# A change to a kernel

A Trainium2 kernel in raw Bass. Each change is traced through the code before it is run; then its result is given, and at the end why.

## The inputs

From the reference program:

~~~python
kernel_name = 'mk_adj_ffn_d1_adj_256_29fe9d'
_drawn_inputs = setup_inputs
def setup_inputs(seed: int = 0):
    np.random.seed(seed)
    _w = jnp.asarray
    def _rec_inputs():
        import jax
        import jax.numpy as jnp
        _gk = jax.random.key(seed)
        x = -0.0005207 + 1.001 * jax.random.normal(jax.random.fold_in(_gk, 1), (8192, 256), jnp.float32)
        _a = jax.random.bernoulli(jax.random.fold_in(_gk, 2), 0.000488281, (8192, 8192))
        adj = _a.astype(jnp.int32)
        return x, adj
    x, adj = _rec_inputs()
    def _L0_gnn_setup():
        import jax, jax.numpy as jnp
        import numpy as np
        ALPHA = 0.2
        MASK_VAL = -9000000000000000.0
        key = jax.random.key(seed)
        k1, k2, k3, k4 = jax.random.split(key, 4)
        N, Fin, Fout = (8192, 256, 256)
        h = jax.random.normal(k1, (N, Fin), dtype=jnp.float32)
        adj = jax.random.randint(k2, (N, N), 0, 2, dtype=jnp.int32)
        W = jax.random.normal(k3, (Fin, Fout), dtype=jnp.float32) * 0.06
        a = jax.random.normal(k4, (2 * Fout, 1), dtype=jnp.float32) * 0.06
        return {'h': h, 'adj': adj, 'W': W, 'a': a}
    _L0_gnn_all = _L0_gnn_setup()
    _L0_gnn_in = {k: v for k, v in _L0_gnn_all.items() if k in ('W', 'a', )}
    del _L0_gnn_all
    def _L0_ffn_setup():
        import jax, jax.numpy as jnp
        import numpy as np
        B, K, D = (512, 16, 256)
        E = 32
        H = int(D * 0.25)
        key = jax.random.key(seed)
        ks = jax.random.split(key, 7)
        d_rs = D ** (-0.5)
        h_rs = H ** (-0.5)
        x = jax.random.normal(ks[0], (B, K, D), dtype=jnp.float32)
        router_w = jax.random.uniform(ks[1], (E, D), jnp.float32, -d_rs, d_rs)
        router_b = jax.random.uniform(ks[2], (E,), jnp.float32, -d_rs, d_rs)
        W1 = jax.random.uniform(ks[3], (E, D, H), jnp.float32, -h_rs, h_rs)
        b1 = jax.random.uniform(ks[4], (E, H), jnp.float32, -h_rs, h_rs)
        W2 = jax.random.uniform(ks[5], (E, H, D), jnp.float32, -d_rs, d_rs)
        b2 = jax.random.uniform(ks[6], (E, D), jnp.float32, -d_rs, d_rs)
        return {'x': x, 'router_w': router_w, 'router_b': router_b, 'W1': W1, 'b1': b1, 'W2': W2, 'b2': b2}
    _L0_ffn_all = _L0_ffn_setup()
    _L0_ffn_in = {k: v for k, v in _L0_ffn_all.items() if k in ('router_w', 'router_b', 'W1', 'b1', 'W2', 'b2', )}
    del _L0_ffn_all
    return {
        "x": x,
        "adj": adj,
        "L0_gnn_W": _L0_gnn_in["W"],
        "L0_gnn_a": _L0_gnn_in["a"],
        "L0_ffn_router_w": _L0_ffn_in["router_w"],
        "L0_ffn_router_b": _L0_ffn_in["router_b"],
        "L0_ffn_W1": _L0_ffn_in["W1"],
        "L0_ffn_b1": _L0_ffn_in["b1"],
        "L0_ffn_W2": _L0_ffn_in["W2"],
        "L0_ffn_b2": _L0_ffn_in["b2"],
    }
def setup_inputs(seed=0):
    import zlib
    import numpy as np
    out = dict(_drawn_inputs(seed))
    spreads = {}
    factors = {'L0_ffn_b1': 6.415}
    for name, (base, spread) in spreads.items():
        noise = np.random.default_rng([zlib.crc32(name.encode()), seed]).standard_normal(out[name].shape)
        drawn = base * np.exp(spread * noise) if base else spread * noise
        out[name] = jnp.asarray(drawn.astype(out[name].dtype))
    for name, factor in factors.items():
        out[name] = (out[name] * factor).astype(out[name].dtype)
    return out
~~~

## The kernel

This version passes the check below. Parts that the changes do not touch are left out, as marked.

~~~python
import concourse.bass as bass
from concourse import mybir
from collections import namedtuple
from contextlib import ExitStack
P = 128
D = 256
DH = D // P
E = 32
H = 64
ROW = 260
# ... lines 11 to 18 stand in the diff
EPS = 1e-5
# ... lines 20 to 26 stand in the diff
    ALU, ACT, AX = mybir.AluOpType, mybir.ActivationFunctionType, mybir.AxisListType
    N = x.shape[0]
    NS = N // P
    LAG = NS // GROUP
    C = N // Q
    WORDS = C // KEPT
    CAND = Q * TOP * KEPT
# ... lines 34 to 40 stand in the diff
            return ctx.enter_context(nc.sbuf_tensor(name, shape, dt))
        def ps(name, shape, dt=f32):
            return ctx.enter_context(nc.psum_tensor(name, shape, dt))
        def sem(name):
            return ctx.enter_context(nc.semaphore(name))
        ident = sb("ident", [P, P])
        ones_f = sb("ones_f", [P, P])
        ones_b = sb("ones_b", [P, P], bf16)
        before = sb("before", [P, P], bf16)
# ... lines 50 to 53 left out
        direction = sb("direction", [P, E])
# ... lines 55 to 60 stand in the diff
        w_aug = sb("w_aug", [P, DH, D + 2])
# ... lines 62 to 81 left out
        s1 = sb("s1", [P, NS])
# ... lines 83 to 88 left out
        bits = sb("bits", [P, Q * TOP, KEPT], i32)
        code = sb("code", [P, CAND])
        key = sb("key", [P, CAND])
# ... lines 92 to 104 stand in the diff
        mx = sb("mx", [P, 1])
        nmx = sb("nmx", [P, 1])
# ... lines 107 to 114 stand in the diff
        ex = sb("ex", [P, D])
# ... lines 116 to 147 left out
        flagc = sb("flagc", [P, 2])
        flag_i = sb("flag_i", [1, 2], i32)
# ... lines 150 to 158 left out
        psP = ps("psP", [P, 512])
        psW = [ps(f"psW{i}", [P, 512]) for i in range(2)]
        psO = [ps(f"psO{i}", [P, 512]) for i in range(2)]
        psT = ps("psT", [P, 512])
        psL = ps("psL", [P, 512])
        psC = ps("psC", [P, 512])
# ... lines 165 to 169 left out
        consts = sem("consts")
        v_const = sem("v_const")
# ... lines 172 to 181 left out
        v_wh = sem("v_wh")
# ... lines 183 to 187 left out
        v_top = sem("v_top")
# ... lines 189 to 199 stand in the diff
        pe_o = sem("pe_o")
# ... lines 201 to 210 left out
        sc_out = [sem(f"sc_out{i}") for i in range(2)]
        v_flag = sem("v_flag")
        pe_flag = sem("pe_flag")
# ... lines 214 to 232 left out
        y_out = [sem(f"y_out{i}") for i in range(2)]
# ... lines 234 to 240 stand in the diff
                for par in range(2):
                    step(i * 2 + par, par, i, i * 2 + par > 0, i * 2 + par + 1 < LAG)
            pair(0)
            if LAG > 4:
                with eng.Fori(1, LAG // 2 - 1) as i:
                    for par in range(2):
                        step(i * 2 + par, par, i, True, True)
# ... lines 248 to 254 stand in the diff
                for u in range(u0, u1):
# ... lines 256 to 270 left out
        DV_A = 7
# ... lines 272 to 276 left out
        TAIL = 3
# ... lines 278 to 304 left out
        def _(sp):
# ... lines 306 to 344 left out
            def step(u, par, do):
                if do.ahead:
                    load_strip(u + LAG + 1)
                if do.load:
                    load_x(u - 1, 1 - par)
# ... lines 350 to 356 stand in the diff
                def dense(t, par):
# ... lines 358 to 363 left out
                    with sp.Fori(0, NS) as b:
                        sp.wait_ge(d_v, t * DV_STRIP + NS * DV_A + 2 + b * 2 + 1)
                        sp.nop(nofuse=True)
                        sp.dma_start(G[0][:, 0, :], table[bass.ds(b * P, P), :]).then_inc(d_wh, 16)
                        sp.wait_ge(d_wh, (t * NS + b) * 16 + 16)
                        sp.nop(nofuse=True)
                    sp.wait_ge(v_post, (t + NS) * VP + 3)
# ... lines 371 to 379 stand in the diff
            sp.nop(nofuse=True)
            sp.wait_ge(pad_out, 16 * 20)
# ... lines 382 to 390 stand in the diff
                sp.wait_ge(v_y, b + 1)
                sp.nop(nofuse=True)
                sp.dma_start(xb[r][:, :], region[bass.ds(row, P), :]).then_inc(xb_in[r], 16)
            blocks_loop(sp, [(load_block, 0)])
        @block.gpsimd
        def _(pool):
# ... lines 397 to 399 left out
            pool.memset(minus_half[:, :], -0.5).then_inc(consts, 1)
            pool.wait_ge(consts, 4)
            pool.nop(nofuse=True)
            pool.affine_select(out=ident[:, :], in_=ident[:, :], compare_op=ALU.not_equal, fill=1.0, base=0,
# ... lines 404 to 409 stand in the diff
                      allow_small_or_imprecise_dtypes=True).then_inc(consts, 1)
            for tile, at, step_odd in ((region_base, 0, SPAN - 1), (direction, 1, -2),
                                       (first_block, 0, SPAN - P), (pad_shift, 0, 1 - P)):
                by_pair = SPAN if tile in (region_base, first_block) else 0
                pool.iota(tile[:, :], [[by_pair, E // 2], [step_odd, 2]], base=at, channel_multiplier=0,
                          allow_small_or_imprecise_dtypes=True).then_inc(consts, 1)
# ... lines 416 to 421 left out
            for par in range(2):
                pool.dma_start(table[N:N + 1, par * (ROW // 2):(par + 1) * (ROW // 2)],
                               pad_row[0:1, 0:ROW // 2]).then_inc(tab_out[par], 16)
            def inverse_stds(g):
                pool.wait_ge(v_var, g + 1)
# ... lines 427 to 436 stand in the diff
            def group(g, par, i, behind, ahead):
                if ahead:
                    inverse_stds(g + 1)
                pool.wait_ge(v_wh, g * GROUP + GROUP + 2)
                pool.nop(nofuse=True)
                pool.dma_start(table[bass.ds(g * GROUP * P, GROUP * P), :].rearrange("(r p) d -> p r d", p=P),
                               table_rows_sb[par][:, :, :]).then_inc(tab_out[par], 16)
            groups(pool, group)
# ... lines 445 to 452 stand in the diff
            pool.nop(nofuse=True)
            pool.wait_ge(tab_out[1], 16 + 8 * LAG)
# ... lines 455 to 457 left out
            def gather(par, k0, k1, done):
                for k in range(k0, k1):
                    pool.indirect_dma_start(
# ... lines 461 to 475 stand in the diff
                pool.wait_ge(pe_o, u + 1)
# ... lines 477 to 481 left out
            def scatter(w, par):
                pool.wait_ge(v_place, w * VE + VE + VE)
                pool.nop(nofuse=True)
                pool.indirect_dma_start(
# ... lines 486 to 494 stand in the diff
                if do.fetch:
                    gather_waits(u + 1, 1 - par)
                    gather(1 - par, 0, 2, gat)
# ... lines 498 to 511 stand in the diff
# ... lines 512 to 535 left out
        def _(act):
# ... lines 537 to 572 left out
            def transposes2(w):
                act.wait_ge(pe_t2, w + 1)
                act.wait_ge(pe_lg, w + 1)
                act.activation(xT2[:, :, :].rearrange("p h n -> p (h n)"), psT[:, 0:D], ACT.Copy).then_inc(a_x2, 1)
# ... lines 577 to 585 stand in the diff
                    attention_sum(u - 2, par)
                if do.ahead:
                    signs(u + LAG + 1, 1 - par, 1)
                if do.post:
                    elu_exp(u - 2)
                if do.ahead:
                    signs(u + LAG + 1, 1 - par, 2)
                    signs(u + LAG + 1, 1 - par, 3)
                if do.post:
                    transposes2(u - 2)
# ... lines 596 to 602 stand in the diff
                    with act.Fori(0, NS) as b:
                        act.wait_ge(d_v, t * DV_STRIP + NS * DV_A + 2 + b * 2 + 1)
                        act.activation(diag[:, 1, :], scores[:, bass.ds(b * P, P)], ACT.Exp, bias=nmx[:, 0:1],
                                       accum_out=dsum[:, bass.ds(b, 1)]).then_inc(d_a, 1)
# ... lines 607 to 632 left out
        def _(v):
# ... lines 634 to 644 left out
            v.memset(pen[:, :], 0.0)
            v.memset(mean_sb[:, :], 0.0)
# ... lines 647 to 654 stand in the diff
# ... lines 655 to 698 left out
            def decode_second(t):
                at = t * VD
                v.wait_ge(v_dec, at + 6)
                v.nop(nofuse=True)
                v.max(key16[:, TOP:K], key2[:, :]).then_inc(v_dec, 1)
            def decode_keep(t):
# ... lines 705 to 728 stand in the diff
                    v.nop(nofuse=True)
                v.bn_stats(st[:, r, :], xg[par][:, r, :]).then_inc(v_st, 1)
            def group_variances(g):
                v.wait_ge(v_st, g * 2 * GROUP + GROUP)
# ... lines 733 to 749 left out
            def prepare(g, par, i, behind, ahead):
                next_i = i if par == 0 else i + 1
                for r in range(GROUP):
# ... lines 753 to 760 left out
                    if behind and r == 3:
# ... lines 762 to 771 stand in the diff
                            search(g, par, r // 2 - 1)
# ... lines 773 to 783 left out
                v.wait_ge(v_wh, g * GROUP + GROUP + 2)
                v.tensor_copy(s2[:, bass.ds(g * GROUP, GROUP)], table_rows_sb[par][:, :, D])
                v.tensor_copy(s1[:, bass.ds(g * GROUP, GROUP)], table_rows_sb[par][:, :, D + 1]).then_inc(v_s, 1)
# ... lines 787 to 793 stand in the diff
            v.wait_ge(a_xT, 2 * NS + 4)
            v.tensor_reduce(xmean[:, :], xsum[:, :, :], AX.X, ALU.add).then_inc(v_w, 1)
# ... lines 796 to 799 left out
            decode_second(LAG - 1)
            v.wait_ge(pe_w, DH + 3)
# ... lines 802 to 845 stand in the diff
            def post_elu(w):
# ... lines 847 to 856 stand in the diff
# ... lines 857 to 891 left out
            def place_pick(w):
                v.wait_ge(v_place, w * VE + VE + 7)
                v.tensor_tensor_reduce(out=c3[:, :], in0=c2[:, :], in1=oh[:, :], scale=1.0, scalar=0.0,
                                       op0=ALU.mult, op1=ALU.add, accum_out=posf[:, :]).then_inc(v_place, 1)
            def place_position(w, par):
# ... lines 897 to 907 stand in the diff
# ... lines 908 to 915 left out
# ... lines 916 to 921 stand in the diff
                    indices(u + 1, 1 - par)
                if do.attend:
# ... lines 924 to 935 left out
                if do.search:
                    search(t, par, 1)
                if do.place:
# ... lines 939 to 946 stand in the diff
                    search(t, par, 2)
                if do.post:
                    post_elu(w)
# ... lines 950 to 956 stand in the diff
                    post_stats(w, par)
                if do.search:
# ... lines 959 to 964 stand in the diff
                    post_variance(w, par, w)
                if do.search:
# ... lines 967 to 975 left out
                if do.place:
                    place_position(y, 1 - par)
# ... lines 978 to 991 stand in the diff
            v.wait_ge(v_flag, 2)
# ... lines 993 to 1000 stand in the diff
                v.tensor_copy(count[:, :], region_base[:, :])
                v.engine_nop().then_inc(d_v, 1)
                def dense(t, par):
                    A = t * DV_STRIP + 1
                    with v.Fori(0, NS) as b:
                        at = A + b * DV_A
# ... lines 1007 to 1105 left out
        def _(pe):
            pe.sem_inc(pe_xT, 2)
# ... lines 1108 to 1115 stand in the diff
                    pe.wait_ge(v_w, fh)
                    pe.nop(nofuse=True)
                for kh in range(DH):
                    mm = pe.transpose(psT[:, kh * P:(kh + 1) * P], w_raw[:, kh, fh * P:(fh + 1) * P], ident[:, :])
# ... lines 1120 to 1138 left out
            def table_rows(s, r):
                pe.wait_ge(a_xT, 2 * s + 6)
                pe.wait_ge(v_wh, s + 1)
                pe.nop(nofuse=True)
                for h in range(DH):
# ... lines 1144 to 1158 stand in the diff
            groups(pe, group)
            pe.wait_ge(v_w, 3 * DH + 3)
            pe.wait_ge(v_wh, NS + 2)
            pe.nop(nofuse=True)
            for h in range(DH):
# ... lines 1164 to 1189 stand in the diff
                pe.nop(nofuse=True)
                for h in range(DH):
                    mm = pe.transpose(psT[:, h * P:(h + 1) * P], xn2[:, h * P:(h + 1) * P], ident[:, :])
                mm.then_inc(pe_t2, 1)
            def logits(w):
# ... lines 1195 to 1199 left out
                pe.matmul(psL[:, 0:E], ones_f[0:1, :], rb_sb[:, :], start=False, stop=True).then_inc(pe_lg, 1)
            def ranks(w):
                pe.wait_ge(v_place, w * VE + VE + 5)
# ... lines 1203 to 1223 stand in the diff
                    with pe.Fori(0, NS) as b:
                        pe.wait_ge(d_v, t * DV_STRIP + 1 + b * DV_A + 1)
                        pe.matmul(psC[:, 0:P], ones_f[:, :], diag[:, 0, :], start=True, stop=True).then_inc(d_pe, 1)
# ... lines 1227 to 1277 left out
    N = arrays["in_x"].shape[0]
# ... lines 1279 to 1283 left out
~~~

## The check

Each version is built for the chip and then run in the instruction-level simulator with its race detector on. The run must end, and the outputs must be finite and agree with the reference within bounds. A version can fail by a data race, a semaphore race, a deadlock, NaN or inf, wrong values, a read of memory that it has not written, or a refusal by the build. The simulator fills memory that was never written with NaN and refuses most reads of bytes that still belong to an earlier tile.

## Change 1, to the kernel above

~~~diff
--- before.py
+++ after.py
@@ -11,8 +11,9 @@
 Q = 4
 TOP = 8
 K = 16
-K_ALL = 10
-K_MID = 12
+KD = 5
+KT = K - KD
+GATHERS = KD + 1
 RING = 6
 KEPT = 4
 GROUP = 8
@@ -20,7 +21,7 @@
 ALPHA = 0.2
 MASK_VAL = -9000000000000000.0
 NO_TOKEN = 1.0e6
-Does = namedtuple("Does", "ahead search attend fetch load post place")
+Does = namedtuple("Does", "ahead search attend fetch prepare load post place")
 def gat_moe(nc, x, adj, gW, ga, rw, rb, W1, b1, W2, b2, out, table, region):
     f32, i32, u32 = mybir.dt.float32, mybir.dt.int32, mybir.dt.uint32
     bf16, f8 = mybir.dt.bfloat16, mybir.dt.float8e4
@@ -34,7 +35,7 @@
     SPAN = N + 2 * P
     BLOCKS = NS + E - 1
     NULL_ROW = E // 2 * SPAN
-    assert RING % 2 == 0 and BLOCKS // RING <= E and LAG % 2 == 0 and NS % (2 * GROUP) == 0 and NS >= LAG + 4 and 3 * RING <= BLOCKS <= P
+    assert RING % 2 == 0 and 2 * GROUP >= GROUP + GATHERS and BLOCKS // RING <= E and LAG % 2 == 0 and NS % (2 * GROUP) == 0 and NS >= LAG + 4 and 3 * RING <= BLOCKS <= P
     ctx = ExitStack()
     with ctx:
         def sb(name, shape, dt=f32):
@@ -55,6 +56,11 @@
         first_block = sb("first_block", [P, E])
         pad_shift = sb("pad_shift", [P, E])
         token_no = sb("token_no", [P, NS])
+        slot_no = sb("slot_no", [P, P])
+        row_code = sb("row_code", [P, P])
+        tail_no = sb("tail_no", [P, KT])
+        before_f = sb("before_f", [P, P])
+        upto_f = sb("upto_f", [P, P])
         minus_half = sb("minus_half", [P, GROUP])
         part_no = sb("part_no", [P, 1])
         pad_row = sb("pad_row", [P, ROW])
@@ -92,13 +98,23 @@
         key2 = sb("key2", [P, CAND])
         key16 = sb("key16", [P, K])
         keys = sb("keys", [P, NS, K])
-        many = sb("many", [P, 2, 2], bf16)
-        more = sb("more", [1, 2, 2])
-        more_sum = [sb(f"more_sum{i}", [1, 2]) for i in range(2)]
-        gate = sb("gate", [1, NS, 4], i32)
+        tails = sb("tails", [P, NS])
+        tail_sign = [sb(f"tail_sign{i}", [P, KT]) for i in range(2)]
+        tail_row = [sb(f"tail_row{i}", [P, KT + 3]) for i in range(2)]
+        slot_row = [sb(f"slot_row{i}", [P, KT + 3]) for i in range(2)]
+        slot_col = [sb(f"slot_col{i}", [P, KT]) for i in range(2)]
+        slot_key = sb("slot_key", [P, 1])
+        slot_pick = sb("slot_pick", [P, KT])
+        slot_s = sb("slot_s", [P, KT])
+        slot_p = sb("slot_p", [P, 1])
+        begun = sb("begun", [P, P])
+        to_slot = [sb(f"to_slot{i}", [P, P]) for i in range(2)]
+        to_row = [sb(f"to_row{i}", [P, P]) for i in range(2)]
+        most_tail = sb("most_tail", [1, 1])
         most_words = sb("most_words", [P, Q])
-        idx = [sb(f"idx{i}", [P, K], u32) for i in range(2)]
-        G = [sb(f"G{i}", [P, K, ROW]) for i in range(2)]
+        idx = [sb(f"idx{i}", [P, GATHERS], u32) for i in range(2)]
+        G_all = sb("G_all", [P, 2 * GROUP, ROW])
+        G = [G_all[:, i * GROUP:i * GROUP + GATHERS, :] for i in range(2)]
         sc = sb("sc", [P, K])
         pen = sb("pen", [P, K])
         ee = sb("ee", [P, K])
@@ -107,8 +123,8 @@
         pr = sb("pr", [P, K])
         den = sb("den", [P, 1])
         rden = [sb(f"rden{i}", [P, 1]) for i in range(2)]
-        diag = sb("diag", [P, K, P])
-        table_rows_sb = [G[0][:, i * GROUP:(i + 1) * GROUP, :] for i in range(2)]
+        diag = sb("diag", [P, 8, P])
+        table_rows_sb = [G_all[:, i * GROUP:(i + 1) * GROUP, :] for i in range(2)]
         xr = [sb(f"xr{i}", [P, D]) for i in range(2)]
         hh = sb("hh", [P, D])
         um = sb("um", [P, D])
@@ -189,11 +205,18 @@
         v_find = sem("v_find")
         v_dec = sem("v_dec")
         v_idx = sem("v_idx")
-        v_gs = sem("v_gs")
-        pe_gate = sem("pe_gate")
-        gates = sem("gates")
+        a_tail = sem("a_tail")
+        pe_ends = sem("pe_ends")
+        v_ends = sem("v_ends")
+        v_to_slot = sem("v_to_slot")
+        pe_slot = sem("pe_slot")
+        v_slot = sem("v_slot")
+        v_slot_s = sem("v_slot_s")
+        v_tail_idx = sem("v_tail_idx")
+        pe_row_s = sem("pe_row_s")
+        pe_slot_p = sem("pe_slot_p")
         gat = [sem(f"gat{i}") for i in range(2)]
-        gat_more = [sem(f"gat_more{i}") for i in range(2)]
+        null_out = sem("null_out")
         v_sm = sem("v_sm")
         a_p = sem("a_p")
         v_diag = sem("v_diag")
@@ -234,7 +257,8 @@
         VP = 8
         VE = 9
         VD = 8
-        VS = 4
+        VS = 5
+        VT = 4
         NONE_WORD = -float(_word_of_signs(0xB8B8B8B8))
         def groups(eng, step):
             def pair(i):
@@ -248,7 +272,7 @@
             if LAG > 2:
                 pair(LAG // 2 - 1)
         def does(u):
-            return Does(ahead=u + LAG + 1 < NS, search=u + LAG < NS, attend=u < NS, fetch=u + 1 < NS, load=1 <= u < NS + 1,
+            return Does(ahead=u + LAG + 1 < NS, search=u + LAG < NS, attend=u < NS, fetch=u + 1 < NS, prepare=u + 2 < NS, load=1 <= u < NS + 1,
                         post=2 <= u < NS + 2, place=3 <= u < NS + 3)
         def rounds(eng, step):
             def peeled(u0, u1):
@@ -350,7 +374,7 @@
                 if isinstance(u, int) and u >= NS - 2:
                     load_weights(u)
             rounds(sp, step)
-            sp.wait_ge(v_flag, 5)
+            sp.wait_ge(v_flag, 6)
             sp.nop(nofuse=True)
             flag = sp.value_load(flag_i[0:1, 0:1], min_val=0, max_val=4 * P)
             with sp.If(flag > 0):
@@ -371,9 +395,9 @@
                     sp.nop(nofuse=True)
                     sp.dma_start(xr[par][:, :], x[bass.ds(t * P, P), :]).then_inc(xr_in[par], 16)
                 dense_strips(sp, dense)
-                sp.wait_ge(sc_out[0], 16 + 16 * NS)
+                sp.wait_ge(sc_out[0], 16 * NS)
                 sp.nop(nofuse=True)
-                sp.wait_ge(sc_out[1], 16 + 16 * NS)
+                sp.wait_ge(sc_out[1], 16 * NS)
                 sp.nop(nofuse=True)
             pad_experts(sp, 0, 10, pad_out)
             sp.wait_ge(v_plan, PLAN_STEPS)
@@ -382,9 +406,11 @@
             sp.nop(nofuse=True)
             sp.wait_ge(pad_out_pool, 16 * (E - 20))
             sp.nop(nofuse=True)
-            sp.wait_ge(sc_out[0], 16 + 8 * NS)
+            sp.wait_ge(null_out, 16)
             sp.nop(nofuse=True)
-            sp.wait_ge(sc_out[1], 16 + 8 * NS)
+            sp.wait_ge(sc_out[0], 8 * NS)
+            sp.nop(nofuse=True)
+            sp.wait_ge(sc_out[1], 8 * NS)
             sp.nop(nofuse=True)
             def load_block(b, r, turn):
                 row = sp.value_load(plan_i[0:1, bass.ds(b, 1)], min_val=0, max_val=NULL_ROW)
@@ -404,6 +430,19 @@
                                pattern=[[-1, P]], channel_multiplier=1).then_inc(consts, 1)
             pool.affine_select(out=before[:, :], in_=ones_b[:, :], compare_op=ALU.is_gt, fill=0.0, base=0,
                                pattern=[[1, P]], channel_multiplier=-1).then_inc(consts, 1)
+            pool.affine_select(out=before_f[:, :], in_=ones_f[:, :], compare_op=ALU.is_gt, fill=0.0, base=0,
+                               pattern=[[1, P]], channel_multiplier=-1).then_inc(consts, 1)
+            pool.affine_select(out=upto_f[:, :], in_=ones_f[:, :], compare_op=ALU.is_ge, fill=0.0, base=0,
+                               pattern=[[1, P]], channel_multiplier=-1).then_inc(consts, 1)
+            pool.iota(slot_no[:, :], [[1, P]], base=0, channel_multiplier=0,
+                      allow_small_or_imprecise_dtypes=True).then_inc(consts, 1)
+            pool.iota(row_code[:, :], [[1, P]], base=1, channel_multiplier=0,
+                      allow_small_or_imprecise_dtypes=True).then_inc(consts, 1)
+            pool.iota(tail_no[:, :], [[1, KT]], base=0, channel_multiplier=0,
+                      allow_small_or_imprecise_dtypes=True).then_inc(consts, 1)
+            for par in range(2):
+                pool.iota(tail_row[par][:, KT + 2:KT + 3], [[0, 1]], base=1, channel_multiplier=1,
+                          allow_small_or_imprecise_dtypes=True).then_inc(consts, 1)
             pool.iota(code_base[:, :, :, :], [[-C, Q], [0, TOP], [-1, KEPT]], base=N, channel_multiplier=0,
                       allow_small_or_imprecise_dtypes=True).then_inc(consts, 1)
             pool.iota(expert_no[:, :], [[1, E]], base=0, channel_multiplier=0,
@@ -427,10 +466,7 @@
                 pool.nop(nofuse=True)
                 pool.tensor_tensor(rs[:, :], ve[:, :], minus_half[:, :], ALU.pow).then_inc(pl_rs, 1)
             inverse_stds(0)
-            for i, done in enumerate(sc_out + gat_more):
-                part = NULL_ROW + i * (P // 4)
-                pool.dma_start(region[part:part + P // 4, :], pad_row[0:P // 4, :]).then_inc(done, 16)
-            pool.memset(G[1][:, :, :], 0.0).then_inc(consts, 1)
+            pool.dma_start(region[NULL_ROW:NULL_ROW + P, :], pad_row[:, :]).then_inc(null_out, 16)
             last_row = pool.to_reg(N - 1)
             mean_row = pool.to_reg(N)
             last_region_row = pool.to_reg(NULL_ROW - 1)
@@ -445,8 +481,6 @@
             pool.wait_ge(v_wh, NS + 2 + 1)
             pool.nop(nofuse=True)
             pool.dma_start(table[N:N + 1, :], mean_sb[:, :]).then_inc(mean_out, 16)
-            pool.wait_ge(consts, 15)
-            pool.nop(nofuse=True)
             pool.wait_ge(v_s, LAG)
             pool.nop(nofuse=True)
             pool.wait_ge(tab_out[0], 16 + 8 * LAG)
@@ -461,15 +495,6 @@
                         out=G[par][:, k, :], out_offset=None, in_=table[:, :],
                         in_offset=bass.IndirectOffsetOnAxis(ap=idx[par][:, k:k + 1], axis=0),
                         bounds_check=mean_row if k == 0 else last_row, oob_is_err=False).then_inc(done[par], 16)
-            def gather_more(u, par):
-                pool.wait_ge(gates, u + 1)
-                pool.nop(nofuse=True)
-                above_all = pool.value_load(gate[0:1, bass.ds(u, 1), 0:1], min_val=0, max_val=1)
-                with pool.If(above_all > 0):
-                    gather(par, K_ALL, K_MID, gat_more)
-                    above_mid = pool.value_load(gate[0:1, bass.ds(u, 1), 1:2], min_val=0, max_val=1)
-                    with pool.If(above_mid > 0):
-                        gather(par, K_MID, K, gat_more)
             def gather_waits(u, par):
                 pool.wait_ge(v_idx, u + 1)
                 pool.nop(nofuse=True)
@@ -486,9 +511,13 @@
                     out=region[:, :], out_offset=bass.IndirectOffsetOnAxis(ap=posu[par][:, 0:1], axis=0),
                     in_=x1[par][:, :], in_offset=None, bounds_check=last_region_row, oob_is_err=False
                 ).then_inc(sc_out[par], 16)
+            def gather_tail(u, par):
+                pool.wait_ge(v_tail_idx, u + 1)
+                pool.nop(nofuse=True)
+                gather(par, KD, GATHERS, gat)
             gather_waits(0, 0)
-            gather(0, 0, K_ALL, gat)
-            gather_more(0, 0)
+            gather(0, 0, KD, gat)
+            gather_tail(0, 0)
             def step(u, par, do):
                 if do.post and not do.search:
                     inverse_std(u - 2, par)
@@ -498,14 +527,14 @@
                 if do.post and do.search:
                     inverse_std(u - 2, par)
                 if do.fetch:
-                    gather(1 - par, 2, 5, gat)
+                    gather(1 - par, 2, 4, gat)
                 if do.place:
                     scatter(u - 3, 1 - par)
                 if do.fetch:
-                    gather(1 - par, 5, K_ALL, gat)
-                    gather_more(u + 1, 1 - par)
+                    gather(1 - par, 4, KD, gat)
+                    gather_tail(u + 1, 1 - par)
             rounds(pool, step)
-            pool.wait_ge(v_flag, 5)
+            pool.wait_ge(v_flag, 6)
             pool.nop(nofuse=True)
             flag = pool.value_load(flag_i[0:1, 0:1], min_val=0, max_val=4 * P)
             with pool.If(flag > 0):
@@ -577,9 +606,20 @@
             def softmax_exp(u):
                 act.wait_ge(v_sm, u * VS + VS)
                 act.activation(pr[:, :], ee[:, :], ACT.Exp, bias=nmx[:, 0:1], accum_out=den[:, 0:1]).then_inc(a_p, 1)
+            def count_tail(u, par):
+                act.wait_ge(pe_slot, u + 1)
+                act.wait_ge(v_dec, u * VD + VD)
+                act.activation(tail_sign[par][:, :], keys[:, bass.ds(u, 1), KD:K].rearrange("p o k -> p (o k)"), ACT.Sign,
+                               accum_out=tails[:, bass.ds(u, 1)]).then_inc(a_tail, 1)
+                act.activation(tail_row[par][:, 0:KT], keys[:, bass.ds(u, 1), KD:K].rearrange("p o k -> p (o k)"),
+                               ACT.Copy).then_inc(a_tail, 1)
             for q in range(Q):
                 signs(LAG, 0, q)
+            for u in range(2):
+                count_tail(u, u)
             def step(u, par, do):
+                if do.prepare:
+                    count_tail(u + 2, par)
                 if do.ahead:
                     signs(u + LAG + 1, 1 - par, 0)
                 if do.post:
@@ -596,7 +636,7 @@
                 if do.attend:
                     softmax_exp(u)
             rounds(act, step)
-            act.wait_ge(v_flag, 5)
+            act.wait_ge(v_flag, 6)
             flag = act.value_load(flag_i[0:1, 0:1], min_val=0, max_val=4 * P)
             with act.If(flag > 0):
                 def dense(t, par):
@@ -647,8 +687,8 @@
             for par in range(2):
                 v.memset(x1[par][:, :], 0.0)
                 v.memset(hT[par][:, :], 1.0)
-            v.memset(more_sum[0][:, :], 16.0).then_inc(v_const, 1)
-            v.wait_ge(consts, 14)
+            v.memset(slot_s[:, :], 0.0).then_inc(v_const, 1)
+            v.wait_ge(consts, 21)
             v.tensor_copy(count[:, :], region_base[:, :]).then_inc(v_const, 1)
             for h in range(DH):
                 v.wait_ge(pe_w, h + 1)
@@ -705,24 +745,6 @@
                 at = t * VD
                 v.wait_ge(v_dec, at + 7)
                 v.tensor_copy(keys[:, bass.ds(t, 1), :], key16[:, :].unsqueeze(1)).then_inc(v_dec, 1)
-            def gate_flags(t):
-                v.wait_ge(v_dec, (t + 1) * VD + VD)
-                v.tensor_scalar(many[:, :, :], keys[:, bass.ds(t, 2), K_ALL:K_MID + 1:K_MID - K_ALL], 0.0, None,
-                                ALU.is_gt).then_inc(v_gs, 1)
-            def set_gates(t, bank):
-                at = t * 2
-                v.wait_ge(pe_gate, t + 2)
-                v.tensor_scalar(more[:, :, :].rearrange("p t k -> p (t k)"), bank[0:1, 0:4], 0.0, None,
-                                ALU.is_gt).then_inc(v_gs, 1)
-                v.wait_ge(v_gs, at + 2)
-                v.tensor_copy(gate[:, bass.ds(t, 2), 0:2], more[:, :, :])
-                v.scalar_tensor_tensor(out=more_sum[1][:, :], in0=more[:, :, 0], scalar=16.0 * (K_MID - K_ALL),
-                                       in1=more_sum[0][:, :], op0=ALU.mult, op1=ALU.add).then_inc(v_gs, 1)
-                v.wait_ge(v_gs, at + 3)
-                v.scalar_tensor_tensor(out=more_sum[0][:, :], in0=more[:, :, 1], scalar=16.0 * (K - K_MID),
-                                       in1=more_sum[1][:, :], op0=ALU.mult, op1=ALU.add).then_inc(v_gs, 1)
-                v.wait_ge(v_gs, at + 4)
-                v.tensor_copy(gate[:, bass.ds(t, 2), 2:3].rearrange("p t o -> p (t o)"), more_sum[0][:, :]).then_inc(gates, 2)
             def group_stats(g, par, i, r):
                 if r == 0:
                     v.wait_ge(xg_in[par], i * 16 + 16)
@@ -762,10 +784,6 @@
                         decode_second(g - 1)
                     if behind and r == 4:
                         decode_keep(g - 1)
-                    if behind and par == 0 and r == 5:
-                        gate_flags(g - 2)
-                    if behind and par == 0 and r == 7:
-                        set_gates(g - 2, psC)
                     if r >= 2:
                         table_rows(g, par, i, r - 2)
                         if r % 2 == 0:
@@ -787,7 +805,7 @@
             for r in range(GROUP):
                 group_stats(0, 0, 0, r)
             group_variances(0)
-            v.memset(G[0][:, :, :], 0.0)
+            v.memset(G_all[:, :, :], 0.0)
             groups(v, prepare)
             decode_words(LAG - 1)
             decode_keys(LAG - 1)
@@ -802,44 +820,66 @@
             v.tensor_copy(mean_sb[:, 0:D + 1], psW[0][0:1, 0:D + 1]).then_inc(v_wh, 1)
             v.wait_ge(v_s, LAG)
             decode_keep(LAG - 1)
-            gate_flags(LAG - 2)
-            set_gates(LAG - 2, psC)
             def indices(u, par):
                 v.wait_ge(v_dec, u * VD + VD)
-                v.tensor_scalar(idx[par][:, :], keys[:, bass.ds(u, 1), :].rearrange("p o k -> p (o k)"), -1.0, float(N),
+                v.tensor_scalar(idx[par][:, 0:KD], keys[:, bass.ds(u, 1), 0:KD].rearrange("p o k -> p (o k)"), -1.0, float(N),
                                 ALU.mult, ALU.add).then_inc(v_idx, 1)
+            def slots_of_rows(u, par):
+                v.wait_ge(pe_ends, u + 1)
+                v.tensor_copy(tail_row[par][:, KT:KT + 2], psP[:, 0:2]).then_inc(v_ends, 1)
+                v.wait_ge(v_ends, 2 * u + 1)
+                v.tensor_scalar(begun[:, :], slot_no[:, :], tail_row[par][:, KT:KT + 1], None, ALU.is_ge).then_inc(v_ends, 1)
+                v.wait_ge(v_ends, 2 * u + 2)
+                if not isinstance(u, int) or u >= 2:
+                    v.wait_ge(pe_slot_p, u - 1)
+                v.scalar_tensor_tensor(out=to_slot[par][:, :], in0=slot_no[:, :], scalar=tail_row[par][:, KT + 1:KT + 2],
+                                       in1=begun[:, :], op0=ALU.is_lt, op1=ALU.mult).then_inc(v_to_slot, 1)
+            def rows_of_slots(u, par):
+                at = u * VT
+                v.wait_ge(pe_slot, u + 3)
+                v.tensor_copy(slot_row[par][:, :], psW[0][:, 0:KT + 3]).then_inc(v_slot, 1)
+                v.wait_ge(v_slot, at + 1)
+                v.scalar_tensor_tensor(out=slot_col[par][:, :], in0=tail_no[:, :], scalar=slot_row[par][:, KT:KT + 1],
+                                       in1=part_no[:, 0:1].to_broadcast([P, KT]), op0=ALU.add, op1=ALU.is_equal).then_inc(v_slot, 1)
+                v.tensor_scalar(to_row[par][:, :], row_code[:, :], slot_row[par][:, KT + 2:KT + 3], None,
+                                ALU.is_equal).then_inc(v_slot, 1)
+                v.wait_ge(v_slot, at + 2)
+                v.tensor_tensor_reduce(out=slot_pick[:, :], in0=slot_row[par][:, 0:KT], in1=slot_col[par][:, :], scale=1.0,
+                                       scalar=0.0, op0=ALU.mult, op1=ALU.add, accum_out=slot_key[:, :]).then_inc(v_slot, 1)
+                v.wait_ge(v_slot, at + 4)
+                v.tensor_scalar(idx[par][:, KD:KD + 1], slot_key[:, :], -1.0, float(N), ALU.mult, ALU.add).then_inc(v_tail_idx, 1)
+            def slot_scores(u, par, i16):
+                v.wait_ge(gat[par], i16)
+                v.wait_ge(pe_row_s, u)
+                v.tensor_scalar(slot_s[:, :], slot_col[par][:, :], G[par][:, KD, D:D + 1], None, ALU.mult).then_inc(v_slot_s, 1)
             def penalties(u):
                 v.tensor_scalar(pen[:, 1:K], keys[:, bass.ds(u, 1), 1:K].rearrange("p o k -> p (o k)"), 0.0,
                                 MASK_VAL / ALPHA, ALU.is_equal, ALU.mult).then_inc(v_sm, 1)
-            def load_gates(u):
-                v.wait_ge(gates, u + 1)
-                v.nop(nofuse=True)
-                more_done = v.value_load(gate[0:1, bass.ds(u, 1), 2:3], min_val=16, max_val=16 + 16 * (K - K_ALL) * NS // 2)
-                above_all = v.value_load(gate[0:1, bass.ds(u, 1), 0:1], min_val=0, max_val=1)
-                return more_done, above_all
-            def softmax(u, par, i16, more_done, above_all):
+            def softmax(u, par):
                 at = u * VS
                 v.wait_ge(v_sm, at + 1)
-                v.wait_ge(gat_more[par], more_done)
-                v.nop(nofuse=True)
-                v.wait_ge(gat[par], i16)
-                v.scalar_tensor_tensor(out=sc[:, :], in0=G[par][:, :, D], scalar=s1[:, bass.ds(u, 1)], in1=pen[:, :],
+                v.scalar_tensor_tensor(out=sc[:, 0:KD], in0=G[par][:, 0:KD, D], scalar=s1[:, bass.ds(u, 1)], in1=pen[:, 0:KD],
                                        op0=ALU.add, op1=ALU.add).then_inc(v_sm, 1)
-                v.wait_ge(v_sm, at + 2)
+                v.wait_ge(pe_row_s, u + 1)
+                v.scalar_tensor_tensor(out=sc[:, KD:K], in0=psW[1][:, 0:KT], scalar=s1[:, bass.ds(u, 1)], in1=pen[:, KD:K],
+                                       op0=ALU.add, op1=ALU.add).then_inc(v_sm, 1)
+                v.wait_ge(v_sm, at + 3)
                 v.scalar_tensor_tensor(out=ee[:, :], in0=sc[:, :], scalar=ALPHA, in1=sc[:, :],
                                        op0=ALU.mult, op1=ALU.max).then_inc(v_sm, 1)
-                v.wait_ge(v_sm, at + 3)
+                v.wait_ge(v_sm, at + 4)
                 v.tensor_reduce(nmx[:, :], ee[:, :], AX.X, ALU.max, negate=True).then_inc(v_sm, 1)
+            def weights(u, par):
                 v.wait_ge(a_p, u + 1)
                 v.reciprocal(rden[par][:, :], den[:, :])
                 v.wait_ge(pe_o, u + 2)
                 v.nop(nofuse=True)
-                def diagonals(k0, k1):
-                    return v.tensor_tensor(diag[:, k0:k1, :], ident[:, :].unsqueeze(1).to_broadcast([P, k1 - k0, P]),
-                                           pr[:, k0:k1].unsqueeze(2).to_broadcast([P, k1 - k0, P]), ALU.mult)
-                with v.If(above_all > 0):
-                    diagonals(K_ALL, K)
-                diagonals(0, K_ALL).then_inc(v_diag, 1)
+                v.tensor_tensor(diag[:, 0:KD, :], ident[:, :].unsqueeze(1).to_broadcast([P, KD, P]),
+                                pr[:, 0:KD].unsqueeze(2).to_broadcast([P, KD, P]), ALU.mult).then_inc(v_diag, 1)
+                v.wait_ge(pe_slot_p, u + 1)
+                v.tensor_tensor_reduce(out=slot_pick[:, :], in0=psW[1][:, 0:KT], in1=slot_col[par][:, :], scale=1.0,
+                                       scalar=0.0, op0=ALU.mult, op1=ALU.add, accum_out=slot_p[:, :]).then_inc(v_diag, 1)
+                v.wait_ge(v_diag, 3 * u + 2)
+                v.tensor_scalar(diag[:, KD, :], to_row[par][:, :], slot_p[:, 0:1], None, ALU.mult).then_inc(v_diag, 1)
             def post_min(w):
                 v.wait_ge(a_h, w + 3)
                 v.tensor_scalar(um[:, :], hh[:, :], 0.0, None, ALU.min).then_inc(v_post, 1)
@@ -847,10 +887,11 @@
                 v.wait_ge(a_ex, w + 1)
                 v.scalar_tensor_tensor(out=el[:, :], in0=ex[:, :], scalar=-1.0, in1=hh[:, :],
                                        op0=ALU.add, op1=ALU.max).then_inc(v_post, 1)
-            def post_x1(w, par, i16):
+            def post_x1(w, par, i16, stored=None):
                 v.wait_ge(v_post, w * VP + 2 * VP + 2)
                 v.wait_ge(xr_in[par], i16)
-                v.wait_ge(sc_out[par], i16)
+                if stored is not None:
+                    v.wait_ge(sc_out[par], stored)
                 v.tensor_tensor(x1[par][:, 0:D], el[:, :], xr[par][:, :], ALU.add).then_inc(v_post, 1)
             def post_stats(w, par):
                 v.wait_ge(v_post, w * VP + 2 * VP + 3)
@@ -897,11 +938,14 @@
                 v.wait_ge(v_place, w * VE + VE + 8)
                 v.scalar_tensor_tensor(out=posu[par][:, :], in0=posf[:, :], scalar=-1.0, in1=posf[:, :],
                                        op0=ALU.mult, op1=ALU.max).then_inc(v_place, 1)
+            for u in range(2):
+                slots_of_rows(u, u)
             indices(0, 0)
+            rows_of_slots(0, 0)
             def post_all(w, par, i16, strip):
                 post_min(w)
                 post_elu(w)
-                post_x1(w, par, i16)
+                post_x1(w, par, i16, i16 - 16)
                 post_stats(w, par)
                 post_mean(w, par)
                 post_variance(w, par, strip)
@@ -916,6 +960,8 @@
                 place_position(w, par)
             def half_up(u, par):
                 return (u - par) * 8 + 16
+            def half_done(w, par):
+                return (w - par) * 8
             def step(u, par, do):
                 t, w, y = u + LAG, u - 2, u - 3
                 if do.fetch:
@@ -939,8 +985,8 @@
                     place_one_hot(y)
                 if do.search:
                     find(t, par, 1)
-                if do.attend:
-                    more_done, above_all = load_gates(u)
+                if do.fetch:
+                    rows_of_slots(u + 1, 1 - par)
                 if do.post:
                     post_min(w)
                 if do.search:
@@ -950,7 +996,7 @@
                 if do.search:
                     find(t, par, 2)
                 if do.post:
-                    post_x1(w, par, half_up(w, par))
+                    post_x1(w, par, half_up(w, par), None if isinstance(w, int) and w < 2 else half_done(w, par))
                 if do.search:
                     search(t, par, 3)
                 if do.post:
@@ -959,6 +1005,8 @@
                     find(t, par, 3)
                 if do.post:
                     post_mean(w, par)
+                if do.attend:
+                    slot_scores(u, par, half_up(u, par) * GATHERS)
                 if do.search:
                     decode_words(t)
                 if do.post:
@@ -978,14 +1026,14 @@
                 if do.search:
                     decode_second(t)
                     decode_keep(t)
-                if do.search and par:
-                    gate_flags(t - 1)
+                if do.attend:
+                    softmax(u, par)
                 if do.post:
                     post_norm(w, par)
-                if do.search and par:
-                    set_gates(t - 1, psP)
                 if do.attend:
-                    softmax(u, par, half_up(u, par) * K_ALL, more_done, above_all)
+                    weights(u, par)
+                if do.prepare:
+                    slots_of_rows(u + 2, par)
             rounds(v, step)
             v.tensor_reduce(mx[:, :], keys[:, :, K - 1], AX.X, ALU.max).then_inc(v_flag, 1)
             v.tensor_reduce(nmx[:, :], most_words[:, :], AX.X, ALU.max).then_inc(v_flag, 1)
@@ -993,8 +1041,11 @@
             v.tensor_scalar(flagc[:, 0:1], mx[:, :], 0.0, None, ALU.is_gt).then_inc(v_flag, 1)
             v.tensor_scalar(flagc[:, 1:2], nmx[:, :], NONE_WORD, None, ALU.is_gt).then_inc(v_flag, 1)
             v.wait_ge(pe_flag, 1)
-            v.tensor_copy(flag_i[0:1, 0:1], psL[0:1, 0:1]).then_inc(v_flag, 1)
+            v.tensor_reduce(most_tail[:, :], psC[0:1, 0:NS], AX.X, ALU.max).then_inc(v_flag, 1)
             v.wait_ge(v_flag, 5)
+            v.scalar_tensor_tensor(out=flag_i[0:1, 0:1], in0=most_tail[:, :], scalar=float(P), in1=psL[0:1, 0:1],
+                                   op0=ALU.is_gt, op1=ALU.add).then_inc(v_flag, 1)
+            v.wait_ge(v_flag, 6)
             flag = v.value_load(flag_i[0:1, 0:1], min_val=0, max_val=4 * P)
             with v.If(flag > 0):
                 v.wait_ge(v_place, NS * VE + VE)
@@ -1108,8 +1159,9 @@
             pe.sem_inc(pe_wh, 2)
             pe.sem_inc(pe_o, 2)
             pe.sem_inc(pe_lg, 1)
+            pe.sem_inc(pe_slot, 2)
             pe.wait_ge(const_in, 16 * 5)
-            pe.wait_ge(consts, 14)
+            pe.wait_ge(consts, 21)
             pe.nop(nofuse=True)
             for fh in range(DH):
                 if fh:
@@ -1144,15 +1196,9 @@
                     mm = pe.matmul(psW[r % 2][:, 0:D + 2], xT[r % 2][:, h, :], w_aug[:, h, :],
                                    start=(h == 0), stop=(h == DH - 1))
                 mm.then_inc(pe_wh, 1)
-            def gate_rows(t, bank):
-                pe.wait_ge(v_gs, t * 2 + 1)
-                pe.matmul(bank[0:1, 0:4], ones_b[:, 0:1], many[:, :, :].rearrange("p t k -> p (t k)"),
-                          start=True, stop=True).then_inc(pe_gate, 2)
             def group(g, par, i, behind, ahead):
                 for r in range(GROUP):
                     transposes(g * GROUP + r, r)
-                    if behind and par == 0 and r == 6:
-                        gate_rows(g - 2, psC)
                     if r:
                         table_rows(g * GROUP + r - 1, r - 1)
                 table_rows(g * GROUP + GROUP - 1, GROUP - 1)
@@ -1164,26 +1210,42 @@
                 mm = pe.matmul(psW[0][0:1, 0:D + 2], xmean[:, h:h + 1], w_aug[:, h, :],
                                start=(h == 0), stop=(h == DH - 1))
             mm.then_inc(pe_w, 1)
-            gate_rows(LAG - 2, psC)
-            def weighted_sum(u, par):
-                pe.wait_ge(gates, u + 1)
+            pe.wait_ge(v_wh, NS + 3)
+            def tail_ends(u):
+                pe.wait_ge(a_tail, 2 * u + 1)
+                if not isinstance(u, int) or u:
+                    pe.wait_ge(v_ends, 2 * u - 1)
                 pe.nop(nofuse=True)
-                above_all = pe.value_load(gate[0:1, bass.ds(u, 1), 0:1], min_val=0, max_val=1)
-                pe.wait_ge(v_diag, u + 1)
+                pe.matmul(psP[:, 0:1], before_f[:, :], tails[:, bass.ds(u, 1)], start=True, stop=True)
+                pe.matmul(psP[:, 1:2], upto_f[:, :], tails[:, bass.ds(u, 1)], start=True, stop=True).then_inc(pe_ends, 1)
+            def tail_slots(u, par):
+                pe.wait_ge(v_to_slot, u + 1)
+                pe.wait_ge(a_tail, 2 * u + 2)
+                if not isinstance(u, int) or u:
+                    pe.wait_ge(v_slot, u * VT - VT + 1)
+                pe.nop(nofuse=True)
+                pe.matmul(psW[0][:, 0:KT + 3], to_slot[par][:, :], tail_row[par][:, :], start=True, stop=True
+                          ).then_inc(pe_slot, 1)
+            def tail_scores(u, par):
+                pe.wait_ge(v_slot_s, u + 1)
+                if not isinstance(u, int) or u:
+                    pe.wait_ge(v_diag, u * 3 - 1)
+                pe.nop(nofuse=True)
+                pe.matmul(psW[1][:, 0:KT], to_row[par][:, :], slot_s[:, :], start=True, stop=True).then_inc(pe_row_s, 1)
+            def tail_weights(u, par):
+                pe.wait_ge(a_p, u + 1)
+                pe.nop(nofuse=True)
+                pe.matmul(psW[1][:, 0:KT], to_slot[par][:, :], pr[:, KD:K], start=True, stop=True).then_inc(pe_slot_p, 1)
+            def weighted_sum(u, par, prepare):
+                pe.wait_ge(v_diag, 3 * u + 1)
                 pe.wait_ge(a_h, u + 1)
                 pe.nop(nofuse=True)
-                def products(k0, k1):
-                    for k in range(k0, k1):
-                        mm = pe.matmul(psO[par][:, 0:D], diag[:, k, :], G[par][:, k, 0:D],
-                                       start=(k == 0), stop=(k == K_ALL - 1))
-                    return mm
-                products(0, 1)
-                with pe.If(above_all > 0):
-                    products(K_ALL, K_MID)
-                    above_mid = pe.value_load(gate[0:1, bass.ds(u, 1), 1:2], min_val=0, max_val=1)
-                    with pe.If(above_mid > 0):
-                        products(K_MID, K)
-                products(1, K_ALL).then_inc(pe_o, 1)
+                for k in range(KD):
+                    pe.matmul(psO[par][:, 0:D], diag[:, k, :], G[par][:, k, 0:D], start=(k == 0), stop=False)
+                if prepare:
+                    tail_slots(u + 2, par)
+                pe.wait_ge(v_diag, 3 * u + 3)
+                pe.matmul(psO[par][:, 0:D], diag[:, KD, :], G[par][:, KD, 0:D], start=False, stop=True).then_inc(pe_o, 1)
             def post_transposes(w):
                 pe.wait_ge(v_post, w * VP + 2 * VP + 8)
                 pe.wait_ge(a_x2, w + 1)
@@ -1203,21 +1265,30 @@
                 pe.matmul(psC[:, 0:E], before[:, :], oh[:, :], start=True, stop=True)
                 pe.matmul(psC[:, E:2 * E], ones_b[:, :], oh[:, :], start=True, stop=True).then_inc(pe_cum, 1)
             pe.wait_ge(v_w, 3 * DH + 1)
+            for u in range(2):
+                tail_ends(u)
+            for u in range(2):
+                tail_slots(u, u)
             def step(u, par, do):
+                if do.prepare:
+                    tail_ends(u + 2)
                 if do.place:
                     ranks(u - 3)
-                if do.search and par:
-                    gate_rows(u - 1 + LAG, psP)
+                if do.attend:
+                    tail_scores(u, par)
                 if do.post:
                     post_transposes(u - 2)
                     logits(u - 2)
                 if do.attend:
-                    weighted_sum(u, par)
+                    tail_weights(u, par)
+                if do.attend:
+                    weighted_sum(u, par, do.prepare)
             rounds(pe, step)
             pe.wait_ge(v_flag, 4)
             pe.matmul(psL[0:1, 0:1], flagc[:, 0:1], ones_f[:, 0:1], start=True, stop=False)
-            pe.matmul(psL[0:1, 0:1], flagc[:, 1:2], ones_f[:, 0:1], start=False, stop=True).then_inc(pe_flag, 1)
-            pe.wait_ge(v_flag, 5)
+            pe.matmul(psL[0:1, 0:1], flagc[:, 1:2], ones_f[:, 0:1], start=False, stop=True)
+            pe.matmul(psC[0:1, 0:NS], ones_f[:, 0:1], tails[:, :], start=True, stop=True).then_inc(pe_flag, 1)
+            pe.wait_ge(v_flag, 6)
             flag = pe.value_load(flag_i[0:1, 0:1], min_val=0, max_val=4 * P)
             with pe.If(flag > 0):
                 def dense(t, par):
~~~

### Trace

1. The hunks in order:
   - Constants: KD=5, KT=11, GATHERS=6 replace `K_ALL`/`K_MID`. `Does` gains `prepare`, and one assert is extended.
   - Buffers: gate buffers go. `tails`, `tail_row`, `slot_*`, `begun`, `to_slot`, `to_row` and five constant tiles arrive. `G_all` [P,16,260] carries both `G` halves and `table_rows_sb`; `diag` shrinks to 8.
   - Semaphores: gate ones go. `a_tail`, `pe_ends`, `v_ends`, `v_to_slot`, `pe_slot`, `v_slot`, `v_slot_s`, `v_tail_idx`, `pe_row_s`, `pe_slot_p`, `null_out` arrive. VS=5, VT=4.
   - SP: `v_flag` 6, `sc_out` waits lose 16, `null_out` wait added.
   - Pool: seven constants, one null DMA, `G[1]` memset removed, six gathers per strip with the last after `v_tail_idx`.
   - ACT: `count_tail`.
   - DVE: `slots_of_rows`, `rows_of_slots`, `slot_scores`, split softmax/weights, `post_x1` wait, flag.
   - PE: `tail_ends` (psP), `tail_slots` (psW[0]), `tail_scores` and `tail_weights` (psW[1]), six products, a psC flag product.

2. Do the constants arrive before use? Two affine_selects, three iotas and two `tail_row` iotas add 7, and 14+7=21 is what DVE and PE wait for. `v.memset(slot_s...)` takes the `v_const` increment of the removed `more_sum` memset. The new selects read `ones_f` behind the existing `consts` 4 wait; its own writer lies in omitted lines.

3. What does `G_all` hold before gathers? DVE memsets all 16 slots, then the table rows overwrite them. G[0] is slots 0–5 and G[1] is 8–13, so they are disjoint. Pool waits `v_s` LAG and `tab_out` 16+8*LAG (four DMAs of 16 per parity at LAG=8) before gathering, so neither DVE reads nor table DMAs remain. A skipped out-of-bounds index leaves finite data.

4. Is the tail arithmetic right? `before_f[p,m]` is 1 for m>p, so psP column 0 is the sum of earlier rows' tails, and column 1 includes the row itself. `to_slot[p,s]` is 1 for begin≤s<end. The product gives slot s its row's keys, begin, end and p+1. `slot_col` picks j=s-begin. An unused slot has key 0, hence index N, above `last_row`, so the gather skips it. Its row code is 0, which never equals 1..128, so its `to_row` row is zero. Scores return by `to_row` and weights by `to_slot`; each sum has one nonzero term. `diag[s,KD,r]` then routes slot s to row r. Values agree with the 16 gathers.

5. Can a strip exceed 128 slots? The mean degree is 4, giving an expected excess over 5 of about 0.41 per row, about 52 per strip with spread near 11. 128 is seven spreads away, and larger totals raise the flag through `most_tail > P`.

6. Flag counts: mx, nmx, two flagc (4), most_tail (5), flag_i (6). Every reader now waits 6, and PE still enters at 4. psL is the only PSUM input of the final DVE operation. 257 is below `max_val` 512.

7. Start-up: could PE and DVE block each other? `pe_slot` begins at 2, so `count_tail(0)` and `(1)` pass 1 and 2. PE runs tail_ends(0); tail_ends(1) waits `v_ends` 1, the copy in slots_of_rows(0). tail_slots(0) follows `v_to_slot` 1; tail_slots(1) waits `v_slot` 1. DVE runs slots_of_rows(0), (1), indices(0), then rows_of_slots(0), which needs `pe_slot` 3, the completion of tail_slots(0). Its copy frees tail_slots(1). Pool's gather_tail(0) gets `v_tail_idx` 1. The chain advances.

8. Middle trip u=10. ACT count_tail(12) waits `pe_slot` 13, eleven real increments, so tail_slots(10), issued in PE step 8, is done. PE tail_ends(12) needs `a_tail` 25 and `v_ends` 23, the copy of 11 at DVE step 9's end. DVE rows_of_slots(11) needs `pe_slot` 14, tail_slots(11) from step 9. slot_scores(10) needs `gat[0]` = (80+16)*6 = 576 = 6 strips × 6 × 16. PE tail_scores(10) precedes post_transposes(8), and DVE softmax(10) precedes post_norm(8), so neither order inverts the other.

9. Rest of the trip: post_norm(8) frees the transposes, ACT transposes2 and softmax_exp(10), then tail_weights(10) after `a_p` 11. weights(10) awaits `pe_slot_p` 11, which precedes weighted_sum on PE. Inside weighted_sum, tail_slots(12) waits `v_to_slot` 13 from slots_of_rows(12), which is after weights(10) on DVE and needs only `pe_ends` 13 and `pe_slot_p` 11. Then `v_diag` 33 is already issued. No cycle appears. At u=62, 63 `prepare` is false on ACT, DVE and PE alike.

10. PSUM bank reuse, where the Trainium skill's PSUM page makes two engines in one bank and quadrant an error. psP: tail_ends waits `v_ends` 2u-1, the preceding copy. psW[0]: tail_slots waits `v_slot` 4(u-1)+1, the preceding copy; at first use `v_wh` NS+3 covers the mean's copy. psW[1]: tail_scores(u) waits `v_diag` 3u-1=3(u-1)+2, the slot_p reduction; tail_weights waits `a_p`, which follows sc's read through `v_sm`. Earlier psP users lie in omitted lines; the printed `a_xT` and `v_wh` waits show the preamble's copies drained.

11. SBUF reuse. `tail_row` rewrite by ACT and DVE follows `pe_slot` u+1, that is tail_slots(u-2). `to_slot` rewrite waits `pe_slot_p` u-1, tail_weights(u-2). PE's read of `to_row` of the other parity is covered by softmax(u-1)'s `pe_row_s` wait, and the last read of `slot_col`, in weights(u-1), by the `v_diag` wait there. `slot_s` waits `pe_row_s` u. `pr` is rewritten only after softmax(u+1), which DVE issues after waiting `pe_slot_p` u+1. `idx` is rewritten after slot_scores waited the full `gat`. `diag` waits `pe_o` u+2, which with base 2 is weighted_sum(u-1).

12. Does DVE read its own late results unfenced? The Trainium skill's VectorE page warns that same-engine reads need a semaphore. `slot_row` is fenced by at+1, `slot_col` by at+2, `slot_key` and `to_row` by at+4, `begun` by 2u+2, `slot_p` by 3u+2, and `sc` by at+3 for both parts. All fenced.

13. Scatter counts without the initial 16: half_done(w,par)=(w-par)*8 is 16 per earlier same-parity scatter, and w<2 has none. Totals 8*NS=512=32×16, and 16*NS after the dense pass. `post_all` subtracts 16 likewise. The null block has `null_out` and its wait on SP before region loads.

14. Weighing: no counter disagreed. The riskiest access is PE's double use of psW[1] within one step, closed by `pe.wait_ge(a_p, u + 1)` and `pe.wait_ge(v_diag, u * 3 - 1)`. Remaining doubt lies in omitted lines such as other `consts` waits. The forecast is that it passes.

Verdict before the run: it passes the check (chance of passing: 83 in 100).

### Result

The version passed the check. It also gave the right result on a Trainium2 chip.

## Why change 1 passed

A near version failed with a data race:

~~~text
PsumBankConflict: PSUM bank conflict (core 0): DVE READ(psW0) and the earlier PE WRITE(psW0) both use PSUM bank 1, partitions 0-31, and nothing orders them: the earlier instruction is PE instruction #273 and engine DVE is only synchronized with PE instructions through #272.
Prior Instruction I-7672 :  PE Matmult out=[dt.float32@psW0_set+16:[[512, 128], [1, 14]]] in=[dt.float32@tail_row0_set:[[14, 128], [1, 14]], dt.float32@to_slot0_set:[[128, 128], [1, 128]]] start_tensor_calc=True stop_tensor_calc=True tile_size=(128, 128) tile_position=(0, 0)  update:S[pe_slot]++1
[cut]
~~~

From that version to this one:

~~~diff
--- before.py
+++ after.py
@@ -827,5 +827,5 @@
             def slots_of_rows(u, par):
                 v.wait_ge(pe_ends, u + 1)
-                v.tensor_copy(tail_row[par][:, KT:KT + 2], psW[0][:, 0:2]).then_inc(v_ends, 1)
+                v.tensor_copy(tail_row[par][:, KT:KT + 2], psP[:, 0:2]).then_inc(v_ends, 1)
                 v.wait_ge(v_ends, 2 * u + 1)
                 v.tensor_scalar(begun[:, :], slot_no[:, :], tail_row[par][:, KT:KT + 1], None, ALU.is_ge).then_inc(v_ends, 1)
@@ -838,5 +838,5 @@
                 at = u * VT
                 v.wait_ge(pe_slot, u + 3)
-                v.tensor_copy(slot_row[par][:, :], psW[0][:, 16:16 + KT + 3]).then_inc(v_slot, 1)
+                v.tensor_copy(slot_row[par][:, :], psW[0][:, 0:KT + 3]).then_inc(v_slot, 1)
                 v.wait_ge(v_slot, at + 1)
                 v.scalar_tensor_tensor(out=slot_col[par][:, :], in0=tail_no[:, :], scalar=slot_row[par][:, KT:KT + 1],
@@ -877,5 +877,5 @@
                                 pr[:, 0:KD].unsqueeze(2).to_broadcast([P, KD, P]), ALU.mult).then_inc(v_diag, 1)
                 v.wait_ge(pe_slot_p, u + 1)
-                v.tensor_tensor_reduce(out=slot_pick[:, :], in0=psW[1][:, 16:16 + KT], in1=slot_col[par][:, :], scale=1.0,
+                v.tensor_tensor_reduce(out=slot_pick[:, :], in0=psW[1][:, 0:KT], in1=slot_col[par][:, :], scale=1.0,
                                        scalar=0.0, op0=ALU.mult, op1=ALU.add, accum_out=slot_p[:, :]).then_inc(v_diag, 1)
                 v.wait_ge(v_diag, 3 * u + 2)
@@ -1217,6 +1217,6 @@
                     pe.wait_ge(v_ends, 2 * u - 1)
                 pe.nop(nofuse=True)
-                pe.matmul(psW[0][:, 0:1], before_f[:, :], tails[:, bass.ds(u, 1)], start=True, stop=True)
-                pe.matmul(psW[0][:, 1:2], upto_f[:, :], tails[:, bass.ds(u, 1)], start=True, stop=True).then_inc(pe_ends, 1)
+                pe.matmul(psP[:, 0:1], before_f[:, :], tails[:, bass.ds(u, 1)], start=True, stop=True)
+                pe.matmul(psP[:, 1:2], upto_f[:, :], tails[:, bass.ds(u, 1)], start=True, stop=True).then_inc(pe_ends, 1)
             def tail_slots(u, par):
                 pe.wait_ge(v_to_slot, u + 1)
@@ -1225,18 +1225,16 @@
                     pe.wait_ge(v_slot, u * VT - VT + 1)
                 pe.nop(nofuse=True)
-                pe.matmul(psW[0][:, 16:16 + KT + 3], to_slot[par][:, :], tail_row[par][:, :], start=True, stop=True
+                pe.matmul(psW[0][:, 0:KT + 3], to_slot[par][:, :], tail_row[par][:, :], start=True, stop=True
                           ).then_inc(pe_slot, 1)
             def tail_scores(u, par):
                 pe.wait_ge(v_slot_s, u + 1)
                 if not isinstance(u, int) or u:
-                    pe.wait_ge(v_sm, u * VS - VS + 3)
+                    pe.wait_ge(v_diag, u * 3 - 1)
                 pe.nop(nofuse=True)
                 pe.matmul(psW[1][:, 0:KT], to_row[par][:, :], slot_s[:, :], start=True, stop=True).then_inc(pe_row_s, 1)
             def tail_weights(u, par):
                 pe.wait_ge(a_p, u + 1)
-                if not isinstance(u, int) or u:
-                    pe.wait_ge(v_diag, u * 3 - 1)
                 pe.nop(nofuse=True)
-                pe.matmul(psW[1][:, 16:16 + KT], to_slot[par][:, :], pr[:, KD:K], start=True, stop=True).then_inc(pe_slot_p, 1)
+                pe.matmul(psW[1][:, 0:KT], to_slot[par][:, :], pr[:, KD:K], start=True, stop=True).then_inc(pe_slot_p, 1)
             def weighted_sum(u, par, prepare):
                 pe.wait_ge(v_diag, 3 * u + 1)
~~~

The easiest place to break was the reuse of PSUM banks by the new small products. PE writes ahead, and DVE reads back one strip at a time.

In the near version `tail_ends` and `tail_slots` both wrote `psW[0]`, at columns 0–1 and 16 onward. The message names `PE WRITE(psW0)` at `psW0_set+16`, which is `tail_slots`, against a DVE read of psW0 synchronized one PE instruction short. That read is likely the copy of `psW[0][:, 0:2]` in `slots_of_rows(1)`: `pe_ends` covers `tail_ends(1)`, and the next PE product is `tail_slots(0, 0)`, which nothing orders with it. Disjoint columns do not help. The Trainium skill's PSUM page states that two engines in one bank and quadrant collide whatever the address.

Here the ends go to `psP`, so each bank has one chain. `tail_slots` waits `v_slot` at `u * VT - VT + 1`, the preceding copy, and `tail_ends` waits `2 * u - 1`, the preceding ends copy. In `psW[1]`, `tail_scores` now waits `u * 3 - 1`, the preceding `slot_p` reduction, where the near version had a wait for the score read in its place; both versions also wait `v_slot_s`. `tail_weights` waits `a_p`, whose exponential follows that read through `v_sm`. Whether the near version's psW[1] waits would also fail was not run.

The trace in hindsight. The forecast was right. Step 10 decided it: its waits on psP, psW[0] and psW[1] recount correctly, and the bank split between ends and slots is what the near version lacked.

Step 11 is terse but true at "`pr` is rewritten only after softmax(u+1), which DVE issues after waiting `pe_slot_p` u+1". `softmax` waits `v_sm` and `pe_row_s`. The wait on `pe_slot_p` u+1 stands in `weights(u, par)`, which DVE issues before the next softmax, so the order holds as the step states.

Step 10's claim on earlier psP users and step 2's on the writer of `ones_f` rested on left-out lines. The pass settles those doubts for the simulator; the separate chip run gave the right result.

To carry over. When small matmul results are packed into a shared PSUM bank, check for every PE write there that it waits for all earlier DVE reads of the bank, and every DVE read that no later PE write is free to run, whatever the columns.
